# A change to a kernel

A Trainium2 kernel in raw Bass. Each change is traced through the code before it is run; then its result is given, and at the end why.

## The inputs

The reference program's inputs, by name, type and shape:

~~~text
x: float32 [8, 112, 256]
ctx_1024: float32 [8, 375, 256]
L0_attn_W_qk: float32 [256, 256]
L0_attn_W_v: float32 [256, 256]
L0_attn_alibi_slope: float32 [1]
L0_xattn_Wk: float32 [256, 256]
L0_xattn_Wv: float32 [256, 256]
L0_xattn_bv: float32 [256]
L0_xattn_Wq: float32 [256, 256]
L0_xattn_bq: float32 [256]
L0_xattn_Wo: float32 [256, 256]
L0_xattn_bo: float32 [256]
L0_ffn_gate_w: float32 [8, 256]
L0_ffn_gate_b: float32 [8]
L0_ffn_expert_bias: float32 [8]
L0_ffn_w1: float32 [8, 256, 1024]
L0_ffn_b1: float32 [8, 1024]
L0_ffn_w2: float32 [8, 1024, 256]
L0_ffn_b2: float32 [8, 256]
~~~

## The kernel

This version passes the check below. Parts that the changes do not touch are left out, as marked.

~~~python
from contextlib import ExitStack
import concourse.bass as bass
from concourse import mybir
F32 = mybir.dt.float32
BF16 = mybir.dt.bfloat16
F16 = mybir.dt.float16
I32 = mybir.dt.int32
U32 = mybir.dt.uint32
ALU = mybir.AluOpType
ACT = mybir.ActivationFunctionType
AX = mybir.AxisListType
P = 128
MASKED = -1.0e30
EPS = 1e-5
DROP = 4096
def decoder_layer(nc, x, ctx_in, w_qk, w_v, slope, wk, w_xv, bv, wq, bq, wo, bo,
                  gate_w, gate_b, expert_bias, w1, b1, w2, b2, out):
    B, S, D = x.shape
    SK = ctx_in.shape[1]
    E, _, F = w1.shape
    DC = D // P
# ... lines 22 to 34 stand in the diff
        def sb(name, shape, dt=F32):
            return stack.enter_context(nc.sbuf_tensor(name, shape, dt))
# ... lines 37 to 52 stand in the diff
        m_x = sb("m_x", [P, DC, D])
        c_x = sb("c_x", [P, DC])
# ... lines 55 to 65 stand in the diff
        bv_col = sb("bv_col", [P, DC])
        bv_wide = sb("bv_wide", [P, DC, S])
        bo_row = sb("bo_row", [1, D])
        slope_c = sb("slope_c", [S, 1])
        xw = [sb(f"xw{u}", [S, D]) for u in range(2)]
        sc = sb("sc", [S, S])
        pr = sb("pr", [S, S])
        pT = sb("pT", [S, S])
        y1 = sb("y1", [S, D])
        x1 = sb("x1", [S, D])
# ... lines 76 to 140 stand in the diff
        gathered = [s["gathered0"], s["gathered1"]]
# ... lines 142 to 150 stand in the diff
            def __init__(self, t, u):
                self.t, self.u = t, u
                self.n = 2 * t + u
                self.a, self.b, self.c, self.d, self.g = (self.batch(k) for k in range(5))
            def batch(self, k):
                n = self.n - k
                return n if not isinstance(n, int) or 0 <= n < B else None
            def half(self, k):
# ... lines 159 to 164 stand in the diff
                if between:
                    between(n)
# ... lines 167 to 174 left out
        def _(sp):
            def load_ctx(k, step):
                side, before = step.half(k)
                if not (isinstance(before, int) and before == 0):
# ... lines 179 to 184 stand in the diff
                load(name, dst, src.rearrange("(c p) e -> p c e", p=P))
            def step(p):
                if p.g is not None:
                    sp.wait_ge(s["x2_ready"], p.g + 1)
# ... lines 189 to 194 stand in the diff
            load("slope_in", slope_c[:, :], slope.partition_broadcast(S))
            load("x_in", x_all[:, 1:B, :], x[1:B].rearrange("b s d -> s b d"))
            load_weight("wv_in", raw_wv, w_v)
            load_weight("a_in", raw_wq, wq)
            load_weight("a_in", raw_wk, wk)
            load("a_in", bq_col[:, :], bq.rearrange("(c p) -> p c", p=P))
            load_ctx(0, Step(0, 0))
            load_weight("m_in", raw_wo, wo)
            load_weight("m_in", raw_xv, w_xv)
            load("m_in", bv_col[:, :], bv.rearrange("(c p) -> p c", p=P))
            load("m_in", bo_row[:, :], bo.rearrange("(o d) -> o d", o=1))
            load_ctx(0, Step(0, 1))
# ... lines 207 to 214 stand in the diff
            pool.memset(ident[:, :], 0.0).then_inc(s["ident_ready"], 1)
# ... lines 216 to 225 stand in the diff
                if not (isinstance(before, int) and before == 0):
                    pool.wait_ge(s["y2_ready"], p.c - 1)
                pool.wait_ge(s["bx_ready"], 1)
                pool.tensor_tensor(x1b[side][:, :], x1[:, :], b_x[:, :], ALU.add).then_inc(s["x1b_ready"], 1)
# ... lines 230 to 248 stand in the diff
                    pool.wait_ge(s["x_in" if p.a else "x0_in"], 16)
                if not (isinstance(p.a, int) and p.a < 2):
                    pool.wait_ge(s["uT_psum"], p.a - 1)
                pool.tensor_tensor(xw[side][:, :], x_all[:, bass.ds(p.a, 1), :].rearrange("p o d -> p (o d)"),
                                   ones[0:S, 0:1].to_broadcast([S, D]), ALU.mult).then_inc(s["xw_ready"], 1)
            def step(p):
# ... lines 255 to 273 stand in the diff
                waited(pool)
                pool.indirect_dma_start(xg[u], None, x2_rows, bass.IndirectOffsetOnAxis(ap=idx_in[u][:, :].bitcast(U32), axis=0),
                                        bounds_check=last_row, oob_is_err=False).then_inc(gathered[u], 16)
            def keep(u, k):
                pool.wait_ge(gathered[u], 16 * (k + 1))
                pool.wait_ge(s["y3_ready"], 2 * k + u + 1)
                waited(pool)
                pool.tensor_scalar(x_keep, xg[u], 1.0, 0.0, ALU.mult, ALU.add).then_inc(s["kept"], 1)
# ... lines 282 to 285 left out
            pool.wait_ge(s["used_ready"], 2)
            used = pool.value_load(slots_used[0:1, 0:1], min_val=TILES, max_val=SLOTS)
            with pool.Fori(0, SLOTS // 2) as t:
                for u in range(2):
# ... lines 290 to 297 stand in the diff
                        pool.indirect_dma_start(out.rearrange("b s d -> (b s) d"),
                                                bass.IndirectOffsetOnAxis(ap=idx_out[u][:, :].bitcast(U32), axis=0),
                                                y3n[u], None, bounds_check=last_row, oob_is_err=False).then_inc(scattered[u], 16)
            for u in range(2):
                slots = (used + 1 - u) // 2
                pool.wait_ge(scattered[u], 16 * slots)
# ... lines 304 to 319 stand in the diff
                if p.d is not None:
                    act.wait_ge(s["pcT_psum"], p.d + 1)
                    copy(pcT[:, :, :], bank[2][0:SP_, 0:KC * S].rearrange("p (c n) -> p c n", c=KC)).then_inc(s["pcT_ready"], 1)
                if p.b is not None:
                    act.wait_ge(s["uT_psum"], p.b + 1)
                    copy(uT[:, :, :], cols2(4)).then_inc(s["uT_ready"], 1)
# ... lines 326 to 331 stand in the diff
                if p.c is not None:
                    act.wait_ge(s["x1T_psum"], p.c + 1)
                    copy(x1T[:, :, :], cols2(3)).then_inc(s["x1T_ready"], 1)
                if p.a is not None:
                    act.wait_ge(s["gT_psum"], p.a + 1)
                    copy(gT[:, :, :], cols2(0), SCALE).then_inc(s["gT_ready"], 1)
# ... lines 338 to 340 left out
                if p.c is not None:
                    act.wait_ge(s["cT_psum"], p.c + 1)
                    copy(cT[:, 0, :], bank[5][:, 0:SK]).then_inc(s["cT_ready"], 1)
                    act.wait_ge(s["rT_psum"], p.c + 1)
                    act.wait_ge(s["c_ready"], 1)
                    for d in range(DC):
                        act.activation(rT[:, d, :], cols2(2)[:, d, :], ACT.Identity, bias=c_x[:, d:d + 1]).then_inc(s["rT_ready"], 1)
# ... lines 348 to 353 stand in the diff
            def between(n):
                if n == 1:
                    act.wait_ge(s["wvT_psum"], 1)
                    copy(wvT[:, :, :], bank[4][:, :].rearrange("p (c d) -> p c d", c=DC)).then_inc(s["wvT_ready"], 1)
                if n == 2:
# ... lines 359 to 363 left out
                    copy(woT, bank[7][:, :].rearrange("p (c d) -> p c d", c=DC)).then_inc(s["woT_ready"], 1)
                if n == 3:
                    act.wait_ge(s["m_psum"], 1)
                    copy(m_x[:, :, :], bank[6][:, :].rearrange("p (c d) -> p c d", c=DC)).then_inc(s["m_ready"], 1)
                    act.wait_ge(s["gwT_psum"], 1)
# ... lines 369 to 396 stand in the diff
            def link(ins):
# ... lines 398 to 404 stand in the diff
            link(dve.tensor_copy(sc[:, :], iota_i[0:S, 0:S]))
            dve.tensor_scalar(alibi[:, :], sc[:, :], slope_c[:, 0:1], None, ALU.mult).then_inc(s["alibi_flat"], 1)
            def ln_mean(n, y, rows, k):
                part = st[0:rows, 38 + 6 * n:44 + 6 * n]
                dve.wait_ge(s[f"y{n}_ready"], k + 1 + (n == 3))
                dve.bn_stats(part, y).then_inc(s[f"y{n}_bn"], 1)
            def ln_merge(n, rows, k):
                part = st[0:rows, 38 + 6 * n:44 + 6 * n]
# ... lines 413 to 426 stand in the diff
                    dve.reciprocal(st[0:S, 4:5], st[0:S, 1:2]).then_inc(s["p_inv"], 1)
# ... lines 428 to 440 stand in the diff
                if p.a is not None:
                    dve.wait_ge(s["sc_psum"], p.a + 1)
                    dve.wait_ge(s["alibi_ready"], 1)
# ... lines 444 to 449 stand in the diff
                    dve.tensor_tensor(logit[:, bass.ds(p.g, 1), :].rearrange("p o e -> p (o e)"), bank[7][0:S, 0:E],
                                      gb[:, :], ALU.add).then_inc(s["logit_ready"], 1)
                if p.c is not None:
                    dve.wait_ge(s["sc2_psum"], p.c + 1)
                    dve.tensor_reduce(st[0:S, 2:3], bank[5][0:S, 0:SK], AX.X, ALU.max, negate=True).then_inc(s["sc2_max"], 1)
# ... lines 455 to 463 left out
                if p.d is not None:
                    dve.wait_ge(s["out2_psum"], p.d + 1)
                    dve.wait_ge(s["pc_inv"], p.d + 1)
                    dve.wait_ge(s["x1b_ready"], p.d + 1)
                    dve.scalar_tensor_tensor(y2[:, :], bank[6][0:S, 0:D], st[0:S, 5:6], x1b[p.half(3)[0]][:, :],
                                             ALU.mult, ALU.add).then_inc(s["y2_ready"], 1)
                if p.b is not None:
# ... lines 471 to 481 stand in the diff
                    dve.tensor_copy(bv_wide[:, :, :], bv_col[:, :].unsqueeze(2).to_broadcast([P, DC, S])).then_inc(s["wide_ready"], 1)
                    dve.wait_ge(s["gate_in"], 16 * 3)
# ... lines 484 to 509 stand in the diff
                ins.then_inc(s["route2"], 1)
                return order[0]
            def need(n):
                dve.wait_ge(s["route2"], n)
            def rows(v, n):
                return v.unsqueeze(1).to_broadcast([S, n, v.shape[-1]])
            def cols(v, n):
                return v.unsqueeze(2).to_broadcast([S, v.shape[-1], n])
            token = room(B)
# ... lines 519 to 525 stand in the diff
            need(do(dve.tensor_tensor(earlier, rows(num[:, 0:E], E), cols(num[:, 0:E], E), ALU.is_lt)))
            top = room(B)
            hot = room(B, E)
            pick = room(B)
# ... lines 530 to 585 left out
            a = do(dve.tensor_reduce(owner, starts, AX.X, ALU.add))
            need(b)
            dve.tensor_copy(slots_used[:, 0:1], total[0:1, :]).then_inc(s["used_ready"], 1)
            need(a)
            dve.tensor_copy(slot_expert[:, :], owner[0:1, :]).then_inc(s["used_ready"], 1)
# ... lines 591 to 601 stand in the diff
                dve.tensor_copy(idx_in[u][:, :], row_in[:, bass.ds(n + 2, 1)]).then_inc(idx_ready[u], 1)
# ... lines 603 to 616 stand in the diff
                slot(0, u)
            with dve.Fori(1, SLOTS // 2) as t:
# ... lines 619 to 622 left out
        def _(pe):
            def mm(dst, lhsT, rhs, k, last):
                return pe.matmul(dst, lhsT, rhs, start=(k == 0), stop=(k == last))
            def project(dst, weights, act_T):
                for e in range(DC):
                    for d in range(DC):
                        last = mm(dst[:, e, :], weights[:, d, e * P:(e + 1) * P], act_T[:, d, :], d, DC - 1)
                return last
            def flip(b, src, rows):
                for d in range(DC):
                    last = pe.transpose(cols2(b, rows)[:, d, :], src[:, d * P:(d + 1) * P], ident[0:rows, 0:rows])
                return last
            def flip_weights(b, src):
                dst = bank[b][:, :].rearrange("p (c d) -> p c d", c=DC)
                for d in range(DC):
                    for e in range(DC):
                        last = pe.transpose(dst[:, d, e * P:(e + 1) * P], src[:, e, d * P:(d + 1) * P], ident[:, :])
                return last
            def step(p):
# ... lines 642 to 644 left out
                if p.d is not None:
                    pe.wait_ge(s["pc_ready"], p.d + 1)
                    for k in range(KC):
                        last = pe.transpose(bank[2][0:SP_, k * S:(k + 1) * S], pc[:, k * SP_:(k + 1) * SP_], ident[0:S, 0:S])
                    last.then_inc(s["pcT_psum"], 1)
                if p.b is not None:
# ... lines 651 to 653 left out
                    for d in range(DC):
                        last = mm(cols2(4)[:, d, :], xw[p.half(1)[0]][:, d * P:(d + 1) * P], pT[:, :], 0, 0)
# ... lines 656 to 689 left out
                if p.a is not None:
                    pe.wait_ge(s["gT_ready"], p.a + 1)
                    for d in range(DC):
                        last = mm(bank[3][0:S, 0:S], gT[:, d, :], xT[:, d, :], d, DC - 1)
                    last.then_inc(s["sc_psum"], 1)
                if p.g is not None:
                    pe.wait_ge(s["x2T_ready"], p.g + 1)
                    for d in range(DC):
                        last = mm(bank[7][0:S, 0:E], x2T[:, d, :], gwT[:, d, :], d, DC - 1)
                    last.then_inc(s["gate_psum"], 1)
                if p.c is not None:
                    pe.wait_ge(s["rT_ready"], DC * (p.c + 1))
                    pe.wait_ge(s["cT_ready"], DC * (p.c + 1))
                    for d in range(DC):
                        last = mm(bank[5][0:S, 0:SK], rT[:, d, :], cT[:, d, :], d, DC - 1)
                    last.then_inc(s["sc2_psum"], 1)
                if p.b is not None:
                    pe.wait_ge(s["uT_ready"], p.b + 1)
                    for d in range(DC):
                        last = mm(bank[4][0:S, 0:D], uT[:, d, :], wvT[:, d, :], d, DC - 1)
                    last.then_inc(s["out1_psum"], 1)
                if p.d is not None:
                    pe.wait_ge(s["ccT_ready"], p.d + 1)
                    for d in range(DC):
                        last = mm(bank[6][0:S, 0:D], ccT[:, d, :], m_x[:, d, :], d, DC - 1)
                    last.then_inc(s["out2_psum"], 1)
            def between(n):
# ... lines 717 to 720 left out
                if n == 2:
                    pe.wait_ge(s["a_in"], 16 * 3)
                    for d in range(DC):
                        for e in range(DC):
                            last = mm(bank[6][:, d * D:(d + 1) * D], raw_wq[:, e, d * P:(d + 1) * P], raw_wk[:, e, :], e, DC - 1)
                    last.then_inc(s["a_psum"], 1)
                    for d in range(DC):
                        for e in range(DC):
                            last = mm(bank[5][:, d:d + 1], raw_wk[:, e, d * P:(d + 1) * P], bq_col[:, e:e + 1], e, DC - 1)
# ... lines 730 to 734 left out
                if n == 3:
                    pe.wait_ge(s["woT_ready"], 1)
                    for d in range(DC):
                        for e in range(DC):
                            last = mm(bank[6][:, d * D:(d + 1) * D], raw_xv[:, e, d * P:(d + 1) * P], woT[:, e, :], e, DC - 1)
                    last.then_inc(s["m_psum"], 1)
                    pe.wait_ge(s["gate_in"], 16 * 3)
                    for d in range(DC):
# ... lines 743 to 753 stand in the diff
            pe.wait_ge(s["hot_ready"], 1)
            for b in range(B - 1):
# ... lines 756 to 759 left out
            for b in range(B):
                last = mm(bank[1][:, 0:E], ones16[:, :], oh16[:, b, :], b, B - 1)
            last.then_inc(s["rank_psum"], 1)
            pe.wait_ge(s["table16_ready"], 1)
            for b in range(B):
                last = mm(bank[5][:, 0:2 * COLS], place16[:, b, :], slot16[:, b, :, :].rearrange("p t c -> p (t c)"), b, B - 1)
            last.then_inc(s["table_psum"], 1)
            def flip_rows(u, k):
                pe.wait_ge(gathered[u], 16 * (k + 1))
# ... lines 769 to 799 stand in the diff
                        slot(t, u)
_INS = ["x", "ctx_1024", "L0_attn_W_qk", "L0_attn_W_v", "L0_attn_alibi_slope", "L0_xattn_Wk", "L0_xattn_Wv",
# ... lines 802 to 817 left out
~~~

## The check

Each version is built for the chip and then run in the instruction-level simulator with its race detector on. The run must end, and the outputs must be finite and agree with the reference within bounds. A version can fail by a data race, a semaphore race, a deadlock, NaN or inf, wrong values, a read of memory that it has not written, or a refusal by the build. The simulator fills memory that was never written with NaN and refuses most reads of bytes that still belong to an earlier tile.

## Change 1, to the kernel above

~~~diff
--- before.py
+++ after.py
@@ -22,13 +22,13 @@
     KC = 3
     SP_ = SK // KC
     FC = F // P
-    FH = F // 2
     N = B * S
     TILES = -(-N // P)
     SLOTS = TILES + E - 1
     COLS = SLOTS + 2
     WE = 2 * DC * F
-    BR = F + D
+    QW = WE // 4
+    QF = F // 4
     SCALE = float(D) ** -0.5
     assert S <= P and SP_ * KC == SK and SP_ <= P and DC == 2 and FC * D == DC * F
     with ExitStack() as stack:
@@ -37,16 +37,18 @@
         def sem(name):
             return stack.enter_context(nc.semaphore(name))
         x2_rows = nc.dram_tensor("x2_rows", [N, D], F32, kind="Internal").ap()
-        bias_parts = nc.dram_tensor("bias_parts", [3, E, BR], BF16, kind="Internal").ap()
-        w_ex = sb("w_ex", [P, E * WE])
-        bias_rows = sb("bias_rows", [P, E * BR], BF16)
+        b2_parts = nc.dram_tensor("b2_parts", [3, E, D], BF16, kind="Internal").ap()
+        w_hi = sb("w_hi", [P, E * WE], F16)
+        w_lo = sb("w_lo", [P, E * WE], BF16)
+        b2_rows = sb("b2_rows", [P, E * D], BF16)
+        b1T = sb("b1T", [P, E * FC])
         ident = sb("ident", [P, P])
         ones = sb("ones", [P, P])
         ones3 = sb("ones3", [P, P], BF16)
         alibi = sb("alibi", [S, S])
         num = sb("num", [S, P])
         num16 = sb("num16", [S, P], F16)
-        iota_i = sb("iota_i", [P, 3 * P], I32)
+        iota_i = sb("iota_i", [P, 2 * P + B], I32)
         wqk_s = sb("wqk_s", [P, DC, D])
         wvT = sb("wvT", [P, DC, D])
         a_x = sb("a_x", [P, DC, D])
@@ -55,11 +57,13 @@
         b_x = sb("b_x", [S, D])
         gwT = sb("gwT", [P, DC, E])
         gb = sb("gb", [S, E])
-        shared = sb("shared", [P, 4480])
-        raw = shared[:, 0:5 * DC * D].rearrange("p (n c d) -> p n c d", n=5, c=DC)
+        stage = sb("stage", [P, WE])
+        raw = stage[:, 0:5 * DC * D].rearrange("p (n c d) -> p n c d", n=5, c=DC)
         raw_wv, raw_wo, raw_wq, raw_wk, raw_xv = (raw[:, n] for n in range(5))
-        woT = shared[:, 2560:3072].rearrange("p (c d) -> p c d", c=DC)
-        bst = shared[0:E, 3072:3072 + BR]
+        woT = raw_wq
+        b1_raw = sb("b1_raw", [E * FC, P])
+        b2_raw = sb("b2_raw", [E, D])
+        b2_split = sb("b2_split", [E, 3, D], BF16)
         gw_raw = sb("gw_raw", [E, D])
         gb_raw = sb("gb_raw", [S, 2, E])
         bq_col = sb("bq_col", [P, DC])
@@ -76,65 +80,81 @@
         x1b = [sb(f"x1b{u}", [S, D]) for u in range(2)]
         x2 = sb("x2", [S, D])
         x2T = sb("x2T", [P, DC, S])
-        cw_own = sb("cw_own", [SP_, KC, D])
-        LATE = 2
-        late = [(E - LATE) * WE]
-        def borrow(rows, *shape):
-            n = shape[0] * (shape[1] if len(shape) == 2 else 1)
-            v = w_ex[0:rows, late[0]:late[0] + n]
-            late[0] += n
-            assert late[0] <= E * WE
-            return v.rearrange("p (a b) -> p a b", b=shape[1]) if len(shape) == 2 else v
-        cw = [cw_own, borrow(SP_, KC, D)]
-        x_all = borrow(S, B, D)
-        xT = borrow(P, DC, S)
-        gT = borrow(P, DC, S)
-        uT = borrow(P, DC, S)
-        x1T = borrow(P, DC, S)
-        rT = borrow(P, DC, S)
-        cT = borrow(P, DC, SK)
-        pc = borrow(S, SK)
-        pcT = borrow(SP_, KC, S)
-        ccT = borrow(P, DC, S)
-        y2 = borrow(S, D)
+        work = sb("work", [P, 5888])
+        class Room:
+            def __init__(self):
+                self.at = 0
+            def take(self, rows, *shape, dt=F32):
+                n = 1
+                for d in shape:
+                    n *= d
+                words = n if dt == F32 else n // 2
+                v = work[0:rows, self.at:self.at + words]
+                self.at += words
+                assert self.at <= work.shape[1]
+                if dt != F32:
+                    v = v.bitcast(dt)
+                if len(shape) == 2:
+                    v = v.rearrange("p (a b) -> p a b", b=shape[1])
+                if len(shape) == 3:
+                    v = v.rearrange("p (a b c) -> p a b c", b=shape[1], c=shape[2])
+                return v
+        own = sb("cw_own", [SP_, KC, D])
+        room = Room()
+        cw = [own[:, :, :], room.take(SP_, KC, D)]
+        x_all = room.take(S, B, D)
+        xT = room.take(P, DC, S)
+        gT = room.take(P, DC, S)
+        uT = room.take(P, DC, S)
+        x1T = room.take(P, DC, S)
+        rT = room.take(P, DC, S)
+        cT = room.take(P, DC, SK)
+        pc = room.take(S, SK)
+        pcT = room.take(SP_, KC, S)
+        ccT = room.take(P, DC, S)
+        y2 = room.take(S, D)
         st = sb("st", [P, 64])
         logit = sb("logit", [S, B, E])
-        rt = sb("rt", [S, 2200])
-        bpart = rt[0:E, 0:3 * BR // 2].bitcast(BF16).rearrange("p (n f) -> p n f", n=3)
         oh16 = sb("oh16", [S, B, E], BF16)
         low16 = sb("low16", [S, P], BF16)
         ones16 = sb("ones16", [S, P], BF16)
-        place16 = sb("place16", [S, B, P], F16)
-        slot16 = sb("slot16", [S, B, 2, COLS], F16)
         row_in = sb("row_in", [P, COLS], I32)
         row_out = sb("row_out", [P, COLS], I32)
         slot_expert = sb("slot_expert", [1, COLS], I32)
         slots_used = sb("slots_used", [1, 2], I32)
         idx_in = [sb(f"idx_in{u}", [P, 1], I32) for u in range(2)]
         idx_out = [sb(f"idx_out{u}", [P, 1], I32) for u in range(2)]
-        hid = shared[:, 0:F]
-        hidT = shared[:, F:2 * F].rearrange("p (c n) -> p c n", c=FC)
-        xg = [shared[:, 2048 + D * u:2048 + D * u + D] for u in range(2)]
-        xgT = shared[:, 2560:2816].rearrange("p (c n) -> p c n", c=DC)
-        y3 = shared[:, 2816:3072]
-        y3n = [shared[:, 3072 + D * u:3072 + D * u + D] for u in range(2)]
-        x_keep = shared[:, 3584:3584 + D]
+        room = Room()
+        place16 = room.take(S, B, P, dt=F16)
+        slot16 = room.take(S, B, 2, COLS, dt=F16)
+        hid = room.take(P, F)
+        hid_hi = room.take(P, FC, P, dt=F16)
+        hid_lo = room.take(P, FC, P, dt=BF16)
+        xg = [room.take(P, D) for u in range(2)]
+        xgT_hi = room.take(P, DC, P, dt=F16)
+        xgT_lo = room.take(P, DC, P, dt=BF16)
+        y3 = room.take(P, D)
+        y3n = [room.take(P, D) for u in range(2)]
+        x_keep = room.take(P, D)
         bank = [stack.enter_context(nc.psum_tensor(f"bank{n}", [P, 512], F32)) for n in range(8)]
         def cols2(b, n=S):
             return bank[b][:, 0:DC * n].rearrange("p (c n) -> p c n", c=DC)
         names = """x0_in x_in xw_ready ctx_in0 ctx_in1 wqk_in wv_in
-            slope_in a_in m_in gate_in bias_raw_in experts_in ident_ready ones_ready
+            slope_in a_in m_in gate_in b1_in b2_raw_in ident_ready ones_ready
             alibi_flat alibi_ready wide_ready tables_ready
             wvT_psum wvT_ready woT_psum woT_ready gwT_psum gwT_ready a_psum a_ready m_psum m_ready c_psum
-            c_ready bx_psum bx_ready bias_split bias_stored bias_in bias_zeroed
+            c_ready bx_psum bx_ready b1_psum b1_ready b2_split b2_stored b2_in b2_zeroed
+            stage_in0 stage_in1 stage_in2 stage_in3 hi_ready0 hi_ready1 hi_ready2 hi_ready3
+            lo_ready0 lo_ready1 lo_ready2 lo_ready3
             xT_psum xT_ready gT_psum gT_ready sc_psum sc_biased sc_max p_ready p_inv pT_psum pT_ready
-            uT_psum uT_ready out1_psum y1_ready y1_bn y1_agg y1_stats y1_rstd x1_ready x1b_ready
+            uT_psum uT_ready out1_psum y1_ready y1_bn y1_agg y1_eps y1_rstd x1_ready x1b_ready
             x1T_psum x1T_ready rT_psum rT_ready cT_psum cT_ready sc2_psum sc2_max pc_ready pc_inv
-            pcT_psum pcT_ready ccT_psum ccT_ready out2_psum y2_ready y2_bn y2_agg y2_stats y2_rstd x2_ready x2_stored
+            pcT_psum pcT_ready ccT_psum ccT_ready out2_psum y2_ready y2_bn y2_agg y2_eps y2_rstd x2_ready x2_stored
             x2T_psum x2T_ready gate_psum logit_ready
             route route2 hot_ready rank_psum table16_ready table_psum used_ready
-            idx_ready0 idx_ready1 oidx_ready0 oidx_ready1 gathered0 gathered1 kept xgT_psum xgT_ready h0_psum h1_psum h0_ready h1_ready
-            hT0_psum hT1_psum hT0_ready hT1_ready y3_psum y3_ready y3_bn y3_agg y3_stats y3_rstd o_ready
+            idx_ready0 idx_ready1 oidx_ready0 oidx_ready1 gathered0 gathered1 kept xgT_psum xgT_hi_ready xgT_lo_ready
+            h0_psum h1_psum h2_psum h3_psum h0_ready h1_ready h2_ready h3_ready
+            hi0_ready hi1_ready hi2_ready hi3_ready lo0_ready lo1_ready lo2_ready lo3_ready y3_psum y3_ready y3_bn y3_agg y3_eps y3_rstd o_ready
             scattered0 scattered1 passed""".split()
         s = {n: sem(n) for n in names}
         c_in = [s["ctx_in0"], s["ctx_in1"]]
@@ -142,9 +162,6 @@
         scattered = [s["scattered0"], s["scattered1"]]
         idx_ready = [s["idx_ready0"], s["idx_ready1"]]
         oidx_ready = [s["oidx_ready0"], s["oidx_ready1"]]
-        def wait(e, name, n):
-            if not (isinstance(n, int) and n <= 0):
-                e.wait_ge(s[name], n)
         def waited(e):
             e.sem_inc(s["passed"], 1)
         class Step:
@@ -159,6 +176,14 @@
                 side = (self.u - k) % 2
                 return side, self.t + (self.u - k - side) // 2
         STAGES = 5
+        FIRST = 4
+        assert FIRST + E == B + STAGES - 1
+        def part(w, e, q):
+            return w[:, bass.ds(e * WE + q * QW, QW)]
+        def staged(q):
+            return stage[:, q * QW:(q + 1) * QW]
+        def has_expert(p):
+            return not isinstance(p.n, int) or p.n >= FIRST
         FULL = -(-(STAGES - 1) // 2)
         def run_steps(e, step, between=None):
             for n in range(2 * FULL):
@@ -179,6 +204,21 @@
                     sp.wait_ge(s["ccT_psum"], step.n - k - 1)
                 sp.dma_start(cw[side].rearrange("p c d -> p (c d)") if side else cw[side][:, :, :].rearrange("p c d -> p (c d)"),
                              ctx_in[bass.ds(step.n - k, 1), :, :].rearrange("o (p c) d -> (o p) (c d)", c=KC)).then_inc(c_in[side], 16)
+            def load_expert(e):
+                if isinstance(e, int) and e == 0:
+                    sp.wait_ge(s["bx_psum"], 1)
+                    sp.wait_ge(s["m_psum"], 1)
+                for q in range(4):
+                    if not (isinstance(e, int) and e == 0):
+                        sp.wait_ge(s[f"lo_ready{q}"], e)
+                        sp.wait_ge(s[f"hi_ready{q}"], e)
+                    if q < 2:
+                        src = w1[bass.ds(e, 1), q * P:(q + 1) * P, :].rearrange("o p f -> p (o f)")
+                        sp.dma_start(stage[:, q * QW:(q + 1) * QW], src).then_inc(s[f"stage_in{q}"], 16)
+                    else:
+                        h = q - 2
+                        src = w2[bass.ds(e, 1), h * F // 2:(h + 1) * F // 2, :].rearrange("o (c p) d -> p (o c) d", p=P)
+                        sp.dma_start(stage[:, q * QW:(q + 1) * QW].rearrange("p (c d) -> p c d", d=D), src).then_inc(s[f"stage_in{q}"], 16)
             def load(name, dst, src):
                 sp.dma_start(dst, src, allow_slow_non_contiguous=True).then_inc(s[name], 16)
             def load_weight(name, dst, src):
@@ -189,6 +229,8 @@
                     sp.dma_start(x2_rows[bass.ds(p.g * S, S), :], x2[:, :]).then_inc(s["x2_stored"], 16)
                 if p.batch(1) is not None and not (isinstance(p.n, int) and p.n < 3):
                     load_ctx(1, p)
+                if not (isinstance(p.n, int) and p.n in (FIRST - 1 + E, *range(FIRST - 1))):
+                    load_expert(p.n - FIRST + 1)
             sp.sem_inc(s["x2_stored"], 16)
             load("x0_in", x_all[:, 0, :], x[0])
             load_weight("wqk_in", wqk_s[:, :, :], w_qk)
@@ -207,8 +249,8 @@
             load("gate_in", gw_raw[:, :], gate_w)
             load("gate_in", gb_raw[:, 0, :], gate_b.partition_broadcast(S))
             load("gate_in", gb_raw[:, 1, :], expert_bias.partition_broadcast(S))
-            load("bias_raw_in", bst[:, 0:F], b1)
-            load("bias_raw_in", bst[:, F:BR], b2)
+            load("b1_in", b1_raw[:, :], b1.rearrange("e (c p) -> (e c) p", p=P))
+            load("b2_raw_in", b2_raw[:, :], b2)
             run_steps(sp, step)
         @block.gpsimd
         def _(pool):
@@ -216,10 +258,20 @@
             pool.wait_ge(s["ident_ready"], 1)
             pool.affine_select(out=ident[:, :], in_=ident[:, :], compare_op=ALU.not_equal, fill=1.0, base=0,
                                pattern=[[-1, P]], channel_multiplier=1).then_inc(s["ident_ready"], 1)
-            def rstd(n, k, rows):
-                pool.wait_ge(s[f"y{n}_stats"], k + 1)
-                pool.tensor_tensor(st[0:rows, 8 * n + 2:8 * n + 3], st[0:rows, 8 * n + 2:8 * n + 3], st[0:rows, 40:41],
-                                   ALU.pow).then_inc(s[f"y{n}_rstd"], 1)
+            def normalize(n, dst, y, rows, k):
+                mean, var = st[0:rows, 8 * n + 1:8 * n + 2], st[0:rows, 8 * n + 2:8 * n + 3]
+                pool.wait_ge(s[f"y{n}_agg"], k + 1)
+                pool.tensor_tensor(var, var, st[0:rows, 40:41], ALU.add).then_inc(s[f"y{n}_eps"], 1)
+                pool.wait_ge(s[f"y{n}_eps"], k + 1)
+                pool.tensor_tensor(var, var, st[0:rows, 41:42], ALU.pow).then_inc(s[f"y{n}_rstd"], 1)
+                pool.wait_ge(s[f"y{n}_rstd"], k + 1)
+                waited(pool)
+                return pool.tensor_scalar(dst, y, mean, var, ALU.subtract, ALU.mult)
+            def split_lo(p, q):
+                e = p.n - FIRST
+                pool.wait_ge(s[f"hi_ready{q}"], e + 1)
+                pool.wait_ge(s[f"stage_in{q}"], 16 * (e + 1))
+                pool.tensor_tensor(part(w_lo, e, q), staged(q), part(w_hi, e, q), ALU.subtract).then_inc(s[f"lo_ready{q}"], 1)
             def add_bias(p):
                 side, before = p.half(2)
                 pool.wait_ge(s["x1_ready"], p.c + 1)
@@ -230,19 +282,19 @@
             pool.iota(iota_i[:, 0:P], pattern=[[1, P]], base=0, channel_multiplier=-1).then_inc(s["ones_ready"], 1)
             pool.iota(iota_i[:, P:2 * P], pattern=[[1, P]], base=0, channel_multiplier=0).then_inc(s["ones_ready"], 1)
             pool.iota(iota_i[:, 2 * P:2 * P + B], pattern=[[S, B]], base=0, channel_multiplier=1).then_inc(s["ones_ready"], 1)
-            pool.memset(st[:, 40:41], -0.5).then_inc(s["ones_ready"], 1)
+            pool.memset(st[:, 40:41], EPS).then_inc(s["ones_ready"], 1)
+            pool.memset(st[:, 41:42], -0.5).then_inc(s["ones_ready"], 1)
             pool.memset(ones[:, :], 1.0).then_inc(s["ones_ready"], 1)
             pool.memset(ones3[:, :], 0.0).then_inc(s["ident_ready"], 1)
             pool.memset(ones16[:, :], 1.0).then_inc(s["ones_ready"], 1)
             pool.wait_ge(s["ident_ready"], 3)
             pool.memset(ones3[0:3, :], 1.0).then_inc(s["ones_ready"], 1)
-            pool.wait_ge(s["ones_ready"], 7)
+            pool.wait_ge(s["ones_ready"], 8)
             pool.affine_select(out=low16[:, :], in_=ones16[:, :], compare_op=ALU.is_gt, fill=0.0, base=0,
                                pattern=[[1, P]], channel_multiplier=-1).then_inc(s["ones_ready"], 1)
             pool.wait_ge(s["alibi_flat"], 1)
             pool.affine_select(out=alibi[:, :], in_=alibi[:, :], compare_op=ALU.is_ge, fill=MASKED, base=0,
                                pattern=[[-1, S]], channel_multiplier=1).then_inc(s["alibi_ready"], 1)
-            pool.memset(bias_rows[:, :].bitcast(F32), 0.0).then_inc(s["bias_zeroed"], 1)
             def copy_x(p):
                 side, _ = p.half(0)
                 if isinstance(p.a, int):
@@ -255,19 +307,27 @@
                 if p.a is not None:
                     copy_x(p)
                 if p.c is not None:
-                    rstd(1, p.c, S)
+                    normalize(1, x1[:, :], y1[:, :], S, p.c).then_inc(s["x1_ready"], 1)
                 if p.g is not None:
-                    rstd(2, p.g, S)
+                    pool.wait_ge(s["x2_stored"], 16 * p.g + 16)
+                    if not (isinstance(p.g, int) and p.g == 0):
+                        pool.wait_ge(s["x2T_psum"], p.g)
+                    normalize(2, x2[:, :], y2[:, :], S, p.g).then_inc(s["x2_ready"], 1)
                 if p.c is not None:
                     add_bias(p)
+                if has_expert(p):
+                    split_lo(p, 0)
+                    split_lo(p, 1)
             def between(n):
+                if n == 1:
+                    pool.memset(b2_rows[:, :].bitcast(F32), 0.0).then_inc(s["b2_zeroed"], 1)
                 if n == 3:
-                    pool.wait_ge(s["bias_split"], 1)
-                    pool.dma_start(bias_parts.rearrange("n e f -> e n f"), bpart[:, :, :]).then_inc(s["bias_stored"], 16)
+                    pool.wait_ge(s["b2_split"], 1)
+                    pool.dma_start(b2_parts.rearrange("n e d -> e n d"), b2_split[:, :, :]).then_inc(s["b2_stored"], 16)
             run_steps(pool, step, between)
-            pool.wait_ge(s["bias_stored"], 16)
-            pool.wait_ge(s["bias_zeroed"], 1)
-            pool.dma_start(bias_rows[0:3, :], bias_parts.rearrange("n e f -> n (e f)")).then_inc(s["bias_in"], 16)
+            pool.wait_ge(s["b2_stored"], 16)
+            pool.wait_ge(s["b2_zeroed"], 1)
+            pool.dma_start(b2_rows[0:3, :], b2_parts.rearrange("n e d -> n (e d)")).then_inc(s["b2_in"], 16)
             last_row = pool.to_reg(N - 1)
             def gather(u, k):
                 pool.wait_ge(idx_ready[u], k + 1)
@@ -290,8 +350,7 @@
                     with pool.If(2 * t + u < used):
                         keep(u, t)
                         gather(u, t + 1)
-                        pool.wait_ge(s["y3_stats"], 2 * t + u + 1)
-                        pool.tensor_tensor(st[:, 26:27], st[:, 26:27], st[:, 40:41], ALU.pow).then_inc(s["y3_rstd"], 1)
+                        normalize(3, y3n[u], y3, P, 2 * t + u).then_inc(s["o_ready"], 1)
                         pool.wait_ge(s["o_ready"], 2 * t + u + 1)
                         pool.wait_ge(oidx_ready[u], t + 1)
                         waited(pool)
@@ -304,16 +363,13 @@
                 pool.wait_ge(gathered[u], 16 * (slots + 1))
         @block.scalar
         def _(act):
-            def load_expert(e):
-                act.dma_start(w_ex[:, bass.ds(e * WE, WE // 2)].rearrange("p (c f) -> p c f", c=DC),
-                              w1[bass.ds(e, 1), :, :].rearrange("o (c p) f -> p (o c) f", p=P)).then_inc(s["experts_in"], 16)
-                act.dma_start(w_ex[:, bass.ds(e * WE + WE // 2, WE // 2)].rearrange("p (c d) -> p c d", c=FC),
-                              w2[bass.ds(e, 1), :, :].rearrange("o (c p) d -> p (o c) d", p=P)).then_inc(s["experts_in"], 16)
             def copy(dst, src, scale=1.0):
                 return act.activation(dst, src, ACT.Copy, scale=scale)
+            def split_hi(p, q):
+                e = p.n - FIRST
+                act.wait_ge(s[f"stage_in{q}"], 16 * (e + 1))
+                copy(part(w_hi, e, q), staged(q)).then_inc(s[f"hi_ready{q}"], 1)
             def step(p):
-                if not isinstance(p.n, int) or LATE <= p.n < B:
-                    load_expert(p.n - LATE)
                 if p.b is not None:
                     act.wait_ge(s["pT_psum"], p.b + 1)
                     copy(pT[:, :], bank[1][0:S, 0:S]).then_inc(s["pT_ready"], 1)
@@ -326,6 +382,8 @@
                 if p.a is not None:
                     act.wait_ge(s["xT_psum"], p.a + 1)
                     copy(xT[:, :, :], cols2(0)).then_inc(s["xT_ready"], 1)
+                if has_expert(p):
+                    split_hi(p, 2)
                 if p.d is not None:
                     act.wait_ge(s["ccT_psum"], p.d + 1)
                     copy(ccT[:, :, :], cols2(1)).then_inc(s["ccT_ready"], 1)
@@ -348,6 +406,8 @@
                 if p.a is not None:
                     act.wait_ge(s["sc_max"], p.a + 1)
                     act.activation(pr[:, :], sc[:, :], ACT.Exp, bias=st[0:S, 0:1], accum_out=st[0:S, 1:2]).then_inc(s["p_ready"], 1)
+                if has_expert(p):
+                    split_hi(p, 1)
                 if p.c is not None:
                     act.wait_ge(s["sc2_max"], p.c + 1)
                     act.activation(pc[:, :], bank[5][0:S, 0:SK], ACT.Exp, bias=st[0:S, 2:3], accum_out=st[0:S, 3:4]).then_inc(s["pc_ready"], 1)
@@ -369,28 +429,29 @@
                     copy(gwT[:, :, :], bank[2][:, 0:DC * E].rearrange("p (c d) -> p c d", c=DC)).then_inc(s["gwT_ready"], 1)
                     act.wait_ge(s["bx_psum"], 1)
                     copy(b_x[:, :], bank[7][0:S, 0:D]).then_inc(s["bx_ready"], 1)
+                    act.wait_ge(s["b1_psum"], 1)
+                    copy(b1T[:, :], bank[5][:, 0:E * FC]).then_inc(s["b1_ready"], 1)
             run_steps(act, step, between)
-            act.wait_ge(s["out2_psum"], B)
-            act.wait_ge(s["x2_ready"], B)
-            for e in range(E - LATE, E):
-                load_expert(e)
             def xg_evacuated(n):
                 act.wait_ge(s["xgT_psum"], n + 1)
-                copy(xgT, cols2(6, P)).then_inc(s["xgT_ready"], 1)
+                copy(xgT_hi, cols2(6, P)).then_inc(s["xgT_hi_ready"], 1)
             xg_evacuated(0)
-            act.wait_ge(s["used_ready"], 1)
+            act.wait_ge(s["b1_ready"], 1)
+            act.wait_ge(s["used_ready"], 2)
             used = act.value_load(slots_used[0:1, 0:1], min_val=TILES, max_val=SLOTS)
             with act.Fori(0, SLOTS // 2) as t:
                 for u in range(2):
                     n = 2 * t + u
                     with act.If(n < used):
-                        act.wait_ge(s["h0_psum"], n + 1)
-                        act.activation(hid[:, 0:FH], bank[0][:, :], ACT.Relu).then_inc(s["h0_ready"], 1)
-                        act.wait_ge(s["h1_psum"], n + 1)
-                        act.activation(hid[:, FH:F], bank[1][:, :], ACT.Relu).then_inc(s["h1_ready"], 1)
+                        e = act.value_load(slot_expert[0:1, bass.ds(n, 1)], min_val=0, max_val=E - 1)
+                        for q in range(4):
+                            act.wait_ge(s[f"h{q}_psum"], n + 1)
+                            for k in range(FC // 4):
+                                c = q * FC // 4 + k
+                                last = act.activation(hid[:, c * P:(c + 1) * P], bank[q][:, k * P:(k + 1) * P], ACT.Relu,
+                                                      bias=b1T[:, bass.ds(e * FC + c, 1)])
+                            last.then_inc(s[f"h{q}_ready"], 1)
                         xg_evacuated(n + 1)
-                        act.wait_ge(s["hT1_psum"], n + 1)
-                        copy(hidT[:, FC // 2:FC, :], bank[3][:, :].rearrange("p (c n) -> p c n", c=FC // 2)).then_inc(s["hT1_ready"], 1)
         @block.vector
         def _(dve):
             done = [0]
@@ -398,7 +459,7 @@
                 done[0] += 1
                 ins.then_inc(s["route"], 1)
                 dve.wait_ge(s["route"], done[0])
-            dve.wait_ge(s["ones_ready"], 8)
+            dve.wait_ge(s["ones_ready"], 9)
             dve.wait_ge(s["slope_in"], 16)
             dve.tensor_copy(num[:, :], iota_i[0:S, P:2 * P])
             dve.tensor_copy(num16[:, :], iota_i[0:S, P:2 * P])
@@ -413,14 +474,15 @@
                 dve.wait_ge(s[f"y{n}_bn"], k + 1)
                 waited(dve)
                 dve.bn_aggr(st[0:rows, 8 * n + 1:8 * n + 3], part).then_inc(s[f"y{n}_agg"], 1)
-            def ln_var(n, rows, k):
-                dve.wait_ge(s[f"y{n}_agg"], k + 1)
-                dve.tensor_scalar(st[0:rows, 8 * n + 2:8 * n + 3], st[0:rows, 8 * n + 2:8 * n + 3], EPS, None,
-                                  ALU.add).then_inc(s[f"y{n}_stats"], 1)
-            def ln_apply(n, dst, y, rows, k):
-                dve.wait_ge(s[f"y{n}_rstd"], k + 1)
-                return dve.tensor_scalar(dst, y, st[0:rows, 8 * n + 1:8 * n + 2], st[0:rows, 8 * n + 2:8 * n + 3],
-                                         ALU.subtract, ALU.mult)
+            def split_hi(p, q):
+                e = p.n - FIRST
+                dve.wait_ge(s[f"stage_in{q}"], 16 * (e + 1))
+                dve.tensor_copy(part(w_hi, e, q), staged(q)).then_inc(s[f"hi_ready{q}"], 1)
+            def split_lo(p, q):
+                e = p.n - FIRST
+                dve.wait_ge(s[f"hi_ready{q}"], e + 1)
+                dve.wait_ge(s[f"stage_in{q}"], 16 * (e + 1))
+                dve.tensor_tensor(part(w_lo, e, q), staged(q), part(w_hi, e, q), ALU.subtract).then_inc(s[f"lo_ready{q}"], 1)
             def step(p):
                 if p.b is not None:
                     dve.wait_ge(s["p_ready"], p.b + 1)
@@ -428,13 +490,10 @@
                 if p.d is not None:
                     dve.wait_ge(s["pc_ready"], p.d + 1)
                     dve.reciprocal(st[0:S, 5:6], st[0:S, 3:4]).then_inc(s["pc_inv"], 1)
-                if p.c is not None:
-                    if not (isinstance(p.c, int) and p.c == 0):
-                        dve.wait_ge(s["x1b_ready"], p.c)
-                    ln_apply(1, x1[:, :], y1[:, :], S, p.c).then_inc(s["x1_ready"], 1)
-                if p.g is not None:
-                    dve.wait_ge(s["x2_stored"], 16 * p.g + 16)
-                    ln_apply(2, x2[:, :], y2[:, :], S, p.g).then_inc(s["x2_ready"], 1)
+                if has_expert(p):
+                    split_hi(p, 0)
+                    split_hi(p, 3)
+                    split_lo(p, 3)
                 if p.c is not None:
                     dve.wait_ge(s["cT_psum"], p.c + 1)
                     dve.tensor_copy(cT[:, 1, :], bank[6][:, 0:SK]).then_inc(s["cT_ready"], 1)
@@ -444,6 +503,8 @@
                     dve.tensor_tensor(sc[:, :], bank[3][0:S, 0:S], alibi[:, :], ALU.add).then_inc(s["sc_biased"], 1)
                     dve.wait_ge(s["sc_biased"], p.a + 1)
                     dve.tensor_reduce(st[0:S, 0:1], sc[:, :], AX.X, ALU.max, negate=True).then_inc(s["sc_max"], 1)
+                if has_expert(p):
+                    split_lo(p, 2)
                 if p.g is not None:
                     dve.wait_ge(s["gate_psum"], p.g + 1)
                     dve.wait_ge(s["logit_ready"], 1)
@@ -471,11 +532,8 @@
                     ln_merge(1, S, p.b)
                 if p.d is not None:
                     ln_mean(2, y2[:, :], S, p.d)
-                if p.b is not None:
-                    ln_var(1, S, p.b)
                 if p.d is not None:
                     ln_merge(2, S, p.d)
-                    ln_var(2, S, p.d)
             def between(n):
                 if n == 1:
                     dve.wait_ge(s["m_in"], 16 * 4)
@@ -484,26 +542,18 @@
                     dve.tensor_tensor(gb[:, :], gb_raw[:, 0, :], gb_raw[:, 1, :], ALU.add).then_inc(s["logit_ready"], 1)
                 if n != 2:
                     return
-                dve.wait_ge(s["bias_raw_in"], 16 * 2)
-                hi, mid, low = (bpart[:, n, :] for n in range(3))
-                link(dve.tensor_copy(hi, bst))
-                link(dve.tensor_tensor(bst, bst, hi, ALU.subtract))
-                link(dve.tensor_copy(mid, bst))
-                link(dve.tensor_tensor(bst, bst, mid, ALU.subtract))
-                dve.tensor_copy(low, bst).then_inc(s["bias_split"], 1)
+                dve.wait_ge(s["b2_raw_in"], 16)
+                hi, mid, low = (b2_split[:, n, :] for n in range(3))
+                link(dve.tensor_copy(hi, b2_raw[:, :]))
+                link(dve.tensor_tensor(b2_raw[:, :], b2_raw[:, :], hi, ALU.subtract))
+                link(dve.tensor_copy(mid, b2_raw[:, :]))
+                link(dve.tensor_tensor(b2_raw[:, :], b2_raw[:, :], mid, ALU.subtract))
+                dve.tensor_copy(low, b2_raw[:, :]).then_inc(s["b2_split"], 1)
             run_steps(dve, step, between)
-            at = [0]
+            scratch = Room()
+            scratch.at = 4800
             def room(*shape):
-                n = 1
-                for d in shape:
-                    n *= d
-                v = rt[:, at[0]:at[0] + n]
-                at[0] += n
-                if len(shape) == 2:
-                    v = v.rearrange("p (a b) -> p a b", b=shape[1])
-                if len(shape) == 3:
-                    v = v.rearrange("p (a b c) -> p a b c", b=shape[1], c=shape[2])
-                return v
+                return scratch.take(S, *shape)
             order = [0]
             def do(ins, *after):
                 order[0] += 1
@@ -519,7 +569,6 @@
             back = room(E)
             bound = room(TILES)
             earlier = room(E, E)
-            dve.wait_ge(s["bias_stored"], 16)
             dve.tensor_copy(token, iota_i[0:S, 2 * P:2 * P + B])
             dve.tensor_scalar(back, num[:, 0:E], -1.0, float(E), ALU.mult, ALU.add)
             dve.tensor_scalar(bound, num[:, 0:TILES], float(P), None, ALU.mult)
@@ -591,11 +640,16 @@
             dve.wait_ge(s["table_psum"], 1)
             for u in range(2):
                 dve.tensor_copy(idx_in[u][:, :], bank[5][:, u:u + 1]).then_inc(idx_ready[u], 1)
-            unused = hidT[:, 0, 0:COLS]
+            unused = y3[:, 0:COLS]
             need(do(dve.tensor_scalar(unused, bank[5][:, COLS:2 * COLS], -float(DROP), float(DROP), ALU.mult, ALU.add)))
             do(dve.tensor_copy(row_in[:, :], bank[5][:, 0:COLS]))
             need(do(dve.tensor_tensor(row_out[:, :], bank[5][:, 0:COLS], unused, ALU.add)))
             dve.sem_inc(s["y3_ready"], 1)
+            def flat(v):
+                return v.rearrange("p c n -> p (c n)")
+            def xg_rest(n):
+                dve.wait_ge(s["xgT_hi_ready"], n + 1)
+                dve.tensor_tensor(xgT_lo, cols2(6, P), xgT_hi, ALU.subtract).then_inc(s["xgT_lo_ready"], 1)
             def slot(t, u):
                 n = 2 * t + u
                 dve.wait_ge(s["kept"], n + 1)
@@ -603,14 +657,18 @@
                 if not (isinstance(t, int) and t == 0):
                     dve.wait_ge(scattered[u], 16 * t)
                 dve.tensor_copy(idx_out[u][:, :], row_out[:, bass.ds(n, 1)]).then_inc(oidx_ready[u], 1)
-                dve.wait_ge(s["hT0_psum"], n + 1)
-                dve.tensor_copy(hidT[:, 0:FC // 2, :], bank[2][:, :].rearrange("p (c n) -> p c n", c=FC // 2)).then_inc(s["hT0_ready"], 1)
+                for q in range(4):
+                    at = slice(q * QF, (q + 1) * QF)
+                    dve.wait_ge(s[f"h{q}_ready"], n + 1)
+                    dve.tensor_copy(flat(hid_hi)[:, at], hid[:, at]).then_inc(s[f"hi{q}_ready"], 1)
+                    dve.wait_ge(s[f"hi{q}_ready"], n + 1)
+                    dve.tensor_tensor(flat(hid_lo)[:, at], hid[:, at], flat(hid_hi)[:, at], ALU.subtract).then_inc(s[f"lo{q}_ready"], 1)
+                xg_rest(n + 1)
                 dve.wait_ge(s["y3_psum"], n + 1)
                 dve.tensor_tensor(y3, bank[4][:, 0:D], x_keep, ALU.add).then_inc(s["y3_ready"], 1)
                 ln_mean(3, y3, P, n)
                 ln_merge(3, P, n)
-                ln_var(3, P, n)
-                ln_apply(3, y3n[u], y3, P, n).then_inc(s["o_ready"], 1)
+            xg_rest(0)
             dve.wait_ge(s["used_ready"], 2)
             used = dve.value_load(slots_used[0:1, 0:1], min_val=TILES, max_val=SLOTS)
             for u in range(2):
@@ -743,11 +801,13 @@
                         last = pe.transpose(bank[2][:, d * E:(d + 1) * E], gw_raw[:, d * P:(d + 1) * P], ident[0:E, 0:E])
                     last.then_inc(s["gwT_psum"], 1)
                     pe.wait_ge(s["wide_ready"], 1)
-                    pe.wait_ge(s["ones_ready"], 8)
+                    pe.wait_ge(s["ones_ready"], 9)
                     for e in range(DC):
                         mm(bank[7][0:S, 0:D], bv_wide[:, e, :], woT[:, e, :], e, DC)
                     mm(bank[7][0:S, 0:D], ones[0:1, 0:S], bo_row[:, :], DC, DC).then_inc(s["bx_psum"], 1)
-                    for name in ("m_ready", "gwT_ready", "bx_ready"):
+                    pe.wait_ge(s["b1_in"], 16)
+                    pe.transpose(bank[5][:, 0:E * FC], b1_raw[:, :], ident[0:E * FC, 0:E * FC]).then_inc(s["b1_psum"], 1)
+                    for name in ("m_ready", "gwT_ready", "bx_ready", "b1_ready"):
                         pe.wait_ge(s[name], 1)
             pe.wait_ge(s["ident_ready"], 3)
             run_steps(pe, step, between)
@@ -769,31 +829,37 @@
                 flip(6, xg[u], P).then_inc(s["xgT_psum"], 1)
             flip_rows(0, 0)
             pe.wait_ge(s["used_ready"], 2)
-            pe.wait_ge(s["bias_in"], 16)
-            pe.wait_ge(s["experts_in"], 32 * E)
+            pe.wait_ge(s["b2_in"], 16)
+            for q in range(4):
+                pe.wait_ge(s[f"hi_ready{q}"], E)
+                pe.wait_ge(s[f"lo_ready{q}"], E)
             used = pe.value_load(slots_used[0:1, 0:1], min_val=TILES, max_val=SLOTS)
             def slot(t, u):
                 n = 2 * t + u
                 e = pe.value_load(slot_expert[0:1, bass.ds(n, 1)], min_val=0, max_val=E - 1)
-                pe.wait_ge(s["xgT_ready"], n + 1)
-                for h in range(2):
-                    for d in range(DC):
-                        mm(bank[h][:, :], xgT[:, d, :], w_ex[:, bass.ds(e * WE + d * F + h * FH, FH)], d, DC)
-                    mm(bank[h][:, :], ones3[:, :], bias_rows[:, bass.ds(e * BR + h * FH, FH)], DC, DC).then_inc(s[f"h{h}_psum"], 1)
+                pe.wait_ge(s["xgT_hi_ready"], n + 1)
+                pe.wait_ge(s["xgT_lo_ready"], n + 1)
+                for q in range(4):
+                    for k in range(FC // 4):
+                        c = q * FC // 4 + k
+                        for d in range(DC):
+                            at = bass.ds(e * WE + d * F + c * P, P)
+                            dst = bank[q][:, k * P:(k + 1) * P]
+                            pe.matmul(dst, w_hi[:, at], xgT_hi[:, d, :], start=(d == 0), stop=False)
+                            pe.matmul(dst, w_hi[:, at], xgT_lo[:, d, :], start=False, stop=False)
+                            last = pe.matmul(dst, w_lo[:, at], xgT_hi[:, d, :], start=False, stop=(d == DC - 1))
+                    last.then_inc(s[f"h{q}_psum"], 1)
                 flip_rows(1 - u, t + u)
-                for h in range(2):
-                    pe.wait_ge(s[f"h{h}_ready"], n + 1)
-                    for k in range(FC // 2):
-                        f = h * FC // 2 + k
-                        last = pe.transpose(bank[2 + h][:, k * P:(k + 1) * P], hid[:, f * P:(f + 1) * P], ident[:, :])
-                    last.then_inc(s[f"hT{h}_psum"], 1)
                 pe.wait_ge(s["y3_ready"], n + 1)
-                for h in range(2):
-                    pe.wait_ge(s[f"hT{h}_ready"], n + 1)
-                    for k in range(FC // 2):
-                        f = h * FC // 2 + k
-                        mm(bank[4][:, 0:D], hidT[:, f, :], w_ex[:, bass.ds(e * WE + DC * F + f * D, D)], f, FC)
-                mm(bank[4][:, 0:D], ones3[:, :], bias_rows[:, bass.ds(e * BR + F, D)], FC, FC).then_inc(s["y3_psum"], 1)
+                for c in range(FC):
+                    if c % (FC // 4) == 0:
+                        pe.wait_ge(s[f"hi{c * 4 // FC}_ready"], n + 1)
+                        pe.wait_ge(s[f"lo{c * 4 // FC}_ready"], n + 1)
+                    at = bass.ds(e * WE + DC * F + c * D, D)
+                    pe.matmul(bank[4][:, 0:D], hid_hi[:, c, :], w_hi[:, at], start=(c == 0), stop=False)
+                    pe.matmul(bank[4][:, 0:D], hid_lo[:, c, :], w_hi[:, at], start=False, stop=False)
+                    pe.matmul(bank[4][:, 0:D], hid_hi[:, c, :], w_lo[:, at], start=False, stop=False)
+                pe.matmul(bank[4][:, 0:D], ones3[:, :], b2_rows[:, bass.ds(e * D, D)], start=False, stop=True).then_inc(s["y3_psum"], 1)
             with pe.Fori(0, SLOTS // 2) as t:
                 for u in range(2):
                     with pe.If(2 * t + u < used):
~~~

### Trace

1. Hunks in order.
 - Sizes: FH and BR go; QW = WE/4 and QF = F/4 come.
 - Buffers: w_ex becomes w_hi (F16) and w_lo (BF16). bias_rows becomes b2_rows plus b1T. iota_i narrows. `shared` becomes `stage`, and woT becomes raw_wq. b1_raw, b2_raw and b2_split are new. The borrowed views and rt move into `work`, which is reused by a second Room.
 - Semaphores: stage_in, hi_ready and lo_ready per quarter, b1_*, b2_*, h0..h3, hi/lo 0..3, y*_eps.
 - Steps: FIRST, part, staged, has_expert.
 - SP: load_expert through stage. Bias loads are split in two.
 - Pool: normalize and split_lo, ones_ready counted to 9, st col 41, memset of b2_rows, normalize(3).
 - ACT: split_hi(1, 2), b1T copy from bank 5, Relu with bias per chunk.
 - DVE: split_hi(0, 3), split_lo(3, 2), b2 split, scratch at 4800, hid splitting.
 - PE: b1 transpose into bank 5, transposed first layer in banks 0..3, three-product matmuls.

2. Sizes. Old `bank[h][:, :]` holds FH = 512 columns, so F = 1024, FC = 8, D = 256, WE = 4096, QW = 1024. The new assert gives E = B. w_hi and w_lo at 2 bytes each equal the old w_ex. `stage` is smaller than `shared`, bias_rows shrinks by E*F*2 bytes, and rt (8800 bytes) goes; against that stands work at 23552. For E = 8 the net is a small shrink. The `work` take asserts depend on S and SK.

3. ones_ready: three iotas, EPS, -0.5, ones, ones16 and ones3 make 8. `wait_ge(s["ones_ready"], 8)` comes before low16, which makes 9. DVE and PE wait for 9. Columns 40 and 41 lie below `44 + 6 * (n-1)`, the lowest bn_stats part. This agrees.

4. Where does between(n) run? In run_steps, `if between:` follows directly under `for n in range(2 * FULL)`. m_x is produced in between(3) and used by out2 for d = 0 in step 3, so between(3) comes before step 3 and after step 2.

5. stage reuse. The n = 3 SP step loads e = 0 after bx_psum and m_psum. The last readers of woT are the bx matmuls, and raw_xv is read by the m matmuls. Earlier raw reads are earlier on PE, whose matmuls complete in program order. Later loads wait `lo_ready{q} >= e` and `hi_ready{q} >= e`. At n = 4, expert 0 is split while SP waits for value 1 before loading expert 1. The last load is at n = 10 for e = 7, and n = 11 is excluded. Expert n-4 is split in step n, so every quarter reaches E. No cycle shows: SP waits only on work of its own step.

6. woT now overlies raw_wq. The a matmuls read raw_wq in PE between(2). ACT's copy waits in lines 359 to 363, which are left out, and the flip of wo is in 730 to 734, also left out. Not decided here.

7. normalize on Pool. Does DVE overwrite y1 or st 9:11 for b = k+1 while Pool still reads for c = k? In that step DVE first waits `sc2_psum` p.c + 1, which follows rT, x1T and x1_ready. Closed. For y2, DVE waits `gate_psum` p.g + 1, which follows x2_ready before y2 is written for p.d. Closed too. x2 is rewritten after `x2_stored` 16g+16 and `x2T_psum` g.

8. b1 transpose: `pe.transpose(bank[5][:, 0:E * FC], b1_raw[:, :], ...)`, in PE between(3). Who last used bank 5? In step 2, c = 0: PE writes `bank[5][0:S, 0:SK]` and increments sc2_psum. DVE reads it in `tensor_reduce(st[0:S, 2:3], bank[5][0:S, 0:SK], ... negate=True)`. ACT reads it in `act.activation(pc[:, :], bank[5][0:S, 0:SK], ACT.Exp, ...)`, incrementing pc_ready.

9. What does PE wait for between sc2_psum = 1 and that transpose?
 - End of step 2: `uT_ready` p.b + 1 = 2. ACT's uT copy stands before the Exp of pc in its step, and ACT's queue runs in order, so value 2 says nothing about the Exp.
 - d is None at n = 2, so there is no ccT_ready wait.
 - between(3): `woT_ready` 1, set in ACT between(2), before step 2.
 - `gate_in` 48 is a DMA count.
 - `wide_ready` 1, from DVE between(1).
 - `ones_ready` 9, from Pool at the start.
 - `b1_in` 16, a DMA count.
 None follows sc2_max = 1 or pc_ready = 1.

10. Could an unseen line close it? Lines 735 to 742 are printed and join the hunk at 743, so the n == 3 block is complete. The tail of PE step 2 after sc2 is printed too. The first PE wait on pc_ready is in step 3 under p.d, after the transpose. The `b1_ready` wait follows the transpose and guards only later uses.

11. Do the older between(3) writes have the same flaw? Bank 6 held cT's second half, read before cT_ready = 2, which PE awaits before sc2. Bank 2 held rT, awaited by rT_ready. Bank 7 held woT, awaited by woT_ready. Bank 5 alone has an open reader. The bytes overlap (columns 0..63, partitions 0..S-1), and the Trainium skill's PSUM page says that even a shared bank and quadrant between two engines collides unless software orders them.

12. Remaining places. Second-phase layout: E = 8 puts x_keep's end near 4464, below scratch at 4800. Phase-1 tenants there (y2, ccT) are finished before the last gate_psum. hid: ACT rewrites it for n+1 after h_psum n+1, which follows PE's waits on hi/lo of n. xgT_lo: DVE writes it for n+1 after a flip issued behind the first-layer matmuls of n. Pool reads y3 in normalize(3, n); the next y3 write waits `kept`, and keep comes after the `o_ready` wait. y3_ready starts at 1 and is matched by `k + 1 + (n == 3)`.

13. Weighing: stage reuse, normalize and the slot loop hold as far as printed. The bank 5 write in between(3) is unordered against DVE's max and ACT's Exp of batch 0, both reads of the same bytes. It is met early, before any output, and it is present whatever the timing, since no semaphore links them. The race detector should report it; wrong softmax values would be only a later effect. The forecast is a data race on PSUM bank 5.

Verdict before the run: it fails with a data race (chance of passing: 7 in 100).

### Result

The version failed with a data race.

~~~text
PsumBankConflict: PSUM bank conflict (core 0): PE WRITE(bank5) and the earlier DVE READ(bank5) both use PSUM bank 5, partitions 0-31, and nothing orders them: the earlier instruction is DVE instruction #24 and engine PE is only synchronized with DVE instructions through #21.
Prior Instruction I-1095 : DVE TensorReduce wait:S[sc2_psum]>=1 out=[dt.float32@st_set+2:[[64, 112], [1, 1]]] in=[dt.float32@bank5_set:[[512, 112], [1, 375]]] op=AluOpType.max axis=AxisListType.X negate=True  update:S[sc2_max]++1
Current Instruction I-1785 :  PE Matmult wait:S[b1_in]>=16 out=[dt.float32@bank5_set:[[512, 128], [1, 64]]] in=[dt.float32@ident_set:[[128, 64], [1, 64]], dt.float32@b1_raw_set:[[128, 64], [1, 128]]] start_tensor_calc=True stop_tensor_calc=True is_transpose=True tile_size=(64, 128) tile_position=(0, 0)  update:S[b1_psum]++1
~~~

## Trying a fix

Steps 8 to 10 found this: the PE Matmult waiting on b1_in is the transpose into bank 5, and DVE instruction #24 is the max read after sc2_psum. A pc_ready wait covers both readers, since ACT's Exp waits sc2_max.

~~~diff
--- before.py
+++ after.py
@@ -807,4 +807,5 @@
                     mm(bank[7][0:S, 0:D], ones[0:1, 0:S], bo_row[:, :], DC, DC).then_inc(s["bx_psum"], 1)
                     pe.wait_ge(s["b1_in"], 16)
+                    pe.wait_ge(s["pc_ready"], 1)
                     pe.transpose(bank[5][:, 0:E * FC], b1_raw[:, :], ident[0:E * FC, 0:E * FC]).then_inc(s["b1_psum"], 1)
                     for name in ("m_ready", "gwT_ready", "bx_ready", "b1_ready"):
~~~

The value 1 of pc_ready comes from batch 0's Exp, which ACT and DVE reach in step 2, before anything PE supplies in between(3), so the wait closes both reads and adds no cycle. The later cT write into bank 5 follows b1_ready. What stays open is a second fault hidden behind this one, in the left-out lines, in Pool's reuse of x1 between add_bias and normalize, or in the accuracy of the split products. Chance of passing: 77 in 100.

The patched version passed the check.

The run confirms that no race is left on bank 5 and that no second one was hidden, in the simulator; the patched version was not run on a chip. It cures the fault and keeps the whole change. PE's later wait on `b1_ready` already followed the `Exp` through ACT's queue, but it stands after the transpose and so could not protect it. A bank whose step 2 readers PE already awaits, and which `between(3)` does not otherwise use, is another place, untested.

## Why change 1 failed

The deciding rule, from the Trainium skill's PSUM page: two engines on one bank and quadrant must be ordered by software. Before the change PE wrote nothing into bank 5 in the printed `between(3)`, and its `pc_ready` wait in step 3 came in time. On a chip an overlap raises `PSUM_COLLISION`, and an early write would spoil the max or the `Exp`. Whether the timing meets there is not run.

The trace in hindsight. The forecast before the run was right. Steps 8 to 10 decided it: they named the readers, listed PE's waits and excluded an unseen line, and the message confirms the DVE pair. It does not name ACT's `Exp`, which rests on the code.

Step 12 is off in "x_keep's end near 4464". With S = 112 and E = B = 8, TILES is 7, SLOTS 14, COLS 16, slot16 takes 128 words, and x_keep ends at 4480, still below 4800. Its "(y2, ccT)" is incomplete: pcT and the later part of pc (words 4800 to 5060) also lie above 4800.

Step 2 left the `work` sum open; it comes to 5877 of 5888 words. Step 6 rested on left-out lines; the patched version keeps woT over raw_wq and passes. That pass also settles the stage and normalize doubts for the simulator, Pool's reuse of x1 included.

To carry over. When a setup result is inserted between pipeline steps and put in a PSUM bank the steps use, list every earlier access of that bank and the same quadrants by another engine, those of the step before first, and find for each a wait on the writing engine that orders the write after it; a wait on an earlier instruction of the reader's queue does not count.
